# A change to a kernel

A Trainium2 kernel in raw Bass. Each change is traced through the code before it is run; then its result is given, and at the end why.

## The inputs

The reference program's inputs, by name, type and shape:

~~~text
L0_attn_x: float32 [2, 1024, 128]
L0_attn_Wq: float32 [128, 128]
L0_attn_bq: float32 [128]
L0_attn_Wk: float32 [128, 128]
L0_attn_bk: float32 [128]
L0_attn_Wv: float32 [128, 128]
L0_attn_bv: float32 [128]
L0_attn_Wa: float32 [16, 128]
L0_attn_ba: float32 [16]
L0_attn_Wb: float32 [16, 128]
L0_attn_bb: float32 [16]
L0_attn_conv_q: float32 [128, 1, 4]
L0_attn_conv_k: float32 [128, 1, 4]
L0_attn_conv_v: float32 [128, 1, 4]
L0_attn_Wo: float32 [128, 128]
L0_attn_bo: float32 [128]
L0_ffn_w_gate: float32 [352, 128]
L0_ffn_w_up: float32 [352, 128]
L0_ffn_w_down: float32 [128, 352]
L1_attn_Wqkv: float32 [128, 384]
L1_attn_bqkv: float32 [384]
L1_attn_Wproj: float32 [128, 128]
L1_attn_bproj: float32 [128]
L1_ffn_gate_w: float32 [128, 8]
L1_ffn_sh_gate: float32 [128, 256]
L1_ffn_sh_up: float32 [128, 256]
L1_ffn_sh_down: float32 [256, 128]
L1_ffn_rt_gate: float32 [8, 128, 256]
L1_ffn_rt_up: float32 [8, 128, 256]
L1_ffn_rt_down: float32 [8, 256, 128]
~~~

## The kernel

This version passes the check below. Parts that the changes do not touch are left out, as marked.

~~~python
import concourse.bass as bass
from concourse import mybir
from contextlib import ExitStack
F32 = mybir.dt.float32
BF16 = mybir.dt.bfloat16
I32 = mybir.dt.int32
ALU = mybir.AluOpType
ACT = mybir.ActivationFunctionType
AX = mybir.AxisListType
BATCH, SEQ, D = 2, 1024, 128
TOKENS = BATCH * SEQ
P = 128
TILES = TOKENS // P
# ... lines 14 to 21 left out
EXPERTS = 8
SLOTS = TILES + EXPERTS - 1
# ... lines 24 to 26 left out
class Chain:
    def __init__(self, eng, sem):
        self.eng, self.sem, self.n = eng, sem, 0
    def mark(self, instruction):
        instruction.then_inc(self.sem, 1)
        self.n += 1
        return self.n
    def link(self, instruction):
        self.mark(instruction)
        self.eng.wait_ge(self.sem, self.n)
class Kernel:
    def __init__(self, nc, ctx):
        self.nc, self.ctx, self.stage = nc, ctx, 0
        self.x = self.sb("residual", [P, TILES, D])
        self.stats = self.sb("ln_stats", [P, TILES, 6])
        self.eps = self.sb("ln_eps", [P, 1])
        self.ident = self.sb("ident", [P, P])
# ... lines 44 to 48 left out
    def tile_stats(self, first, count):
        for t in range(first, first + count):
            ins = self.nc.vector.bn_stats(self.stats[:, t, :], self.x[:, t, :])
        return ins
    def sb(self, name, shape, dt=F32, ctx=None):
        return (ctx or self.ctx).enter_context(self.nc.sbuf_tensor(name, shape, dt))
    def ps(self, name, shape, dt=F32, ctx=None):
        return (ctx or self.ctx).enter_context(self.nc.psum_tensor(name, shape, dt))
    def sem(self, name):
        if self.stage_sems is None:
            return self.ctx.enter_context(self.nc.semaphore(name))
        self.stage_sems.append(self.nc.alloc_semaphore(name=name))
        return self.stage_sems[-1]
# ... lines 62 to 68 left out
def keep_busy(k, bank, count):
    for _ in range(count):
        k.nc.tensor.matmul(bank, k.ident[:, :], k.ident[:, :].unsqueeze(1).to_broadcast([P, BANK // P, P]), start=True, stop=True)
class Norm:
    def __init__(self, k, tag, ctx, xn=None):
        self.k, self.nc = k, k.nc
        self.stats = k.stats
# ... lines 76 to 99 left out
    def on_vector_apply(self, dve, at=0, count=TILES):
# ... lines 101 to 107 left out
    def __init__(self, k, tag, width, ctx, spare=None):
# ... lines 109 to 111 left out
        self.scale = k.sb(f"q_scale{tag}", [P, 2, self.nb], ctx=ctx)
# ... lines 113 to 121 left out
    def on_vector(self, ch, src, slot, s_y, halves=False):
        nc, xs, magic = self.nc, self.xs[:, :], self.magic[:, slot, :]
        ch.link(nc.vector.tensor_reduce(self.amax, self.blocks(src), AX.X, ALU.max, apply_absolute_value=True))
# ... lines 125 to 132 left out
        at = [self.half(s) for s in range(2)]
# ... lines 134 to 136 left out
    def on_gpsimd_round(self, slot, at=slice(None)):
# ... lines 138 to 144 left out
class Prepare:
# ... lines 146 to 164 left out
    def on_gpsimd(self, pool):
# ... lines 166 to 168 left out
        nc.gpsimd.affine_select(out=k.ident[:, :], in_=k.ident[:, :], compare_op=ALU.not_equal, fill=1.0,
                                base=0, pattern=[[-1, P]], channel_multiplier=1).then_inc(k.s_ident, 1)
# ... lines 171 to 176 left out
        nc, ch = self.nc, Chain(dve, self.s_dve)
# ... lines 178 to 202 left out
def fp4_ffn(k, tag, a, moe=None, delta=None, causal=None):
# ... lines 204 to 209 left out
    with ExitStack() as ctx:
# ... lines 211 to 218 left out
        gu = k.ps(f"gu{tag}", [P, 2, 2, BANK], ctx=ctx)
# ... lines 220 to 228 left out
        with nc.Block() as block:
# ... lines 230 to 305 left out
            def _(pe):
# ... lines 307 to 353 left out
                def project_last(s):
# ... lines 355 to 357 left out
                    for t, (o, n) in enumerate(KT):
                        ins = nc.tensor.matmul(y[:, s, 0:D], hqT[0:n, s, t, :], k.down_wT[0:n, t, :], start=False, stop=(t == len(KT) - 1),
                                               skip_group_check=True)
# ... lines 361 to 435 left out
HEADS = 16
DH = D // HEADS
TAPS = 4
CHUNK = 32
CHUNKS = SEQ // CHUNK
NC = BATCH * CHUNKS
PAIRS = CHUNK // 2
NORM_EPS = 1e-6
class Delta:
# ... lines 445 to 448 left out
        self.ones = k.sb("ones", [P, 1], ctx=ctx)
        self.pick = k.sb("pick", [P, DH, P], ctx=ctx)
        self.place = k.sb("place", [P, DH, P], ctx=ctx)
# ... lines 452 to 471 left out
    def on_gpsimd(self, pool):
# ... lines 473 to 478 left out
        nc.gpsimd.affine_select(out=heads(self.same_head), in_=heads(self.same_head), compare_op=ALU.is_ge, fill=0.0, base=0,
                                pattern=[[-DH, HEADS], [0, DH]], channel_multiplier=1).then_inc(self.s_mask, 1)
        pool.wait_ge(self.s_mask, 3)
        nc.gpsimd.affine_select(out=heads(self.same_head), in_=heads(self.same_head), compare_op=ALU.is_ge, fill=0.0,
                                base=DH - 1, pattern=[[DH, HEADS], [0, DH]], channel_multiplier=-1).then_inc(self.s_mask, 1)
# ... lines 484 to 524 left out
def delta_front(k, delta, kT, decay, nab, bv, qpad, qdiag, xnT):
# ... lines 526 to 528 left out
    GROUP = BANK // P
# ... lines 530 to 741 left out
def delta_scan(k, delta, hist, qT, kT, decay, nab, bv, s1, qpad, qdiag, xnT):
# ... lines 743 to 748 left out
    UNIT = BANK // 2
    with ExitStack() as ctx:
# ... lines 751 to 768 left out
        s_prod, s_sum, s_u, s_y, s_w, s_o1, s_o2, s_dec, s_added, s_state, s_kept = (
# ... lines 770 to 781 left out
        with nc.Block() as block:
# ... lines 783 to 912 left out
            def _(dve):
# ... lines 914 to 919 left out
                def weights(kind, p):
# ... lines 921 to 925 left out
                    if kind == OWN:
                        u = sums[:, kind, 2]
                        nc.vector.tensor_tensor(u, sums[:, kind, 1], bv[:, two, :], ALU.add).then_inc(s_ub, 1)
# ... lines 929 to 932 left out
                    nc.vector.tensor_tensor(wt[:, kind, 2, :], u[:, 1, :], wt[:, kind, 0, :], ALU.add).then_inc(s_w[kind], 1)
# ... lines 934 to 941 left out
                def join_through(p):
                    dve.wait_ge(s_o2[THROUGH], p + 1)
                    dve.wait_ge(s_added[THROUGH], p + 1)
                    nc.vector.tensor_tensor(hist[:, THROUGH, p], decayed[:, THROUGH], outer2[:, THROUGH], ALU.add).then_inc(s_state[THROUGH], 1)
# ... lines 946 to 967 left out
                nc.vector.tensor_scalar(delta.q_norm[:, 1, :], delta.q_norm[:, 0, :], NORM_EPS, None, ALU.add).then_inc(s_qn, 1)
                dve.wait_ge(s_qn, 1)
                nc.vector.reciprocal(delta.q_scale[:, :], delta.q_norm[:, 1, :])
def delta_starts(k, delta, hist, first, qT, qa, decay, s1, qw, z, zT, za, zw, spare):
# ... lines 972 to 977 left out
    with ExitStack() as ctx:
        ends = spare[:, 0:2 * BATCH * CHUNKS * DH // NC, :].rearrange("p t n -> p (t n)").rearrange(
# ... lines 980 to 982 left out
        S = k.sb("S", [P, 2, BATCH, P], ctx=ctx)
        psR = k.ps("psR", [P, 2, BANK // P, P], ctx=ctx)
        psS = k.ps("psS", [P, 2, BANK // P, P], ctx=ctx)
        s_qa = k.sem("s_qa")
        s_ends, s_fin, s_chain, s_R, s_T, s_S, s_z, s_cleared, s_early = (
            k.sem(n) for n in ("s_ends", "s_fin2", "s_chain", "s_R", "s_T", "s_S", "s_z", "s_first_cleared", "s_early"))
        by_chunk = hist[:, :, LAST].rearrange("p k e (b n) -> p k b n e", b=BATCH)
        with nc.Block() as block:
            @block.gpsimd
            def _(pool):
# ... lines 993 to 997 left out
                for kind in range(2):
                    nc.gpsimd.tensor_copy(ends[:, :, kind].rearrange("p n b e -> p b n e"), by_chunk[:, kind]).then_inc(s_ends, 1)
# ... lines 1000 to 1039 left out
            def _(dve):
# ... lines 1041 to 1047 left out
                for c in range(CHUNKS - 1):
# ... lines 1049 to 1053 left out
                    nc.vector.tensor_tensor(R[:, (c + 1) % 2], psR[:, c % 2, 0:BATCH],
                                            delta.same_head[:, :].unsqueeze(1).to_broadcast([P, BATCH, P]), ALU.mult).then_inc(s_R, 1)
# ... lines 1056 to 1059 left out
            def _(act):
                def spread(c):
# ... lines 1062 to 1068 left out
                    else:
                        for kind in range(2):
                            nc.scalar.copy(fin[:, c % RING, kind].rearrange("p b (h e) -> p b h e", e=DH),
                                           by_chunk[:, kind, :, c, :].unsqueeze(2).to_broadcast([P, BATCH, HEADS, DH])).then_inc(s_fin, 1)
                spread(0)
                spread(1)
                for c in range(CHUNKS):
# ... lines 1076 to 1080 left out
                    nc.scalar.copy(S[:, c % 2], psS[:, c % 2, 0:BATCH]).then_inc(s_S, 1)
                    if c - CHUNKS // 2 - 3 in EARLY_Z:
                        act.wait_ge(s_z, CHUNKS // 2)
                        nc.scalar.copy(*z_group(z, zT, c - CHUNKS // 2 - 3)).then_inc(s_early, 1)
def z_group(z, zT, c):
    at = slice(c * BANK // CHUNK, (c + 1) * BANK // CHUNK)
    return (zT[:, :, at].rearrange("p t n -> p n t"), z[:, c * BANK:(c + 1) * BANK].rearrange("p (n t) -> p n t", t=CHUNK))
def z_scaled(pool, k, zT, za, zw, decay, w1, c):
    at = slice(c * BANK // CHUNK, (c + 1) * BANK // CHUNK)
# ... lines 1090 to 1094 left out
def delta_out(k, delta, hist, first, z, kT, decay, w1, qw, zT, za, zw, oT, spare):
# ... lines 1096 to 1103 left out
    with ExitStack() as ctx:
        ps = k.ps("out_ps", [P, NB, 2, PAIRS, PERB], ctx=ctx)
        through = k.sb("through", [P, 2, LAST, DH, PERB], ctx=ctx)
        extra = spare[:, 0:8, :].rearrange("p t n -> p (t n)").rearrange("p (a q n) -> p a q n", a=2, q=PAIRS)
        s_joined = k.sem("s_joined")
        s_res, s_z, s_za, s_first, s_weighed, s_ready, s_dots, s_extra, s_o, s_copied, s_y = (
            k.sem(n) for n in ("s_dres", "s_zcopied", "s_za", "s_first", "s_weighed", "s_ready", "s_dots", "s_extra", "s_o", "s_ocopied", "s_y"))
# ... lines 1111 to 1115 left out
        with nc.Block() as block:
# ... lines 1117 to 1123 left out
            def _(pe):
# ... lines 1125 to 1134 left out
                def add_extra(n):
                    c = ORDER[n]
                    pe.wait_ge(s_extra, n + 1)
                    nc.tensor.matmul(ps[:, c, 0], k.ident[:, :], extra[:, n % 2], start=False, stop=True).then_inc(s_o, 1)
# ... lines 1139 to 1167 left out
            def _(dve):
                for n, c in enumerate(ORDER):
# ... lines 1170 to 1177 left out
                    nc.vector.tensor_tensor(first[:, 1:, :, at], first[:, 1:, :, at], through[:, n % 2], ALU.add).then_inc(s_joined, 1)
                    nc.vector.tensor_tensor(late, late, spread(by_pair(zT[:, :, :])[:, :, 1, at], PAIRS), ALU.mult).then_inc(s_weighed, 1)
                    if n >= 1:
                        dve.wait_ge(s_weighed, n + 1)
                        nc.vector.tensor_tensor(hist[:, 0, :, :, at], hist[:, 0, :, :, at], late, ALU.add).then_inc(s_ready, 1)
# ... lines 1183 to 1186 left out
                    nc.vector.tensor_tensor(extra[:, n % 2, 0], extra[:, n % 2, 0], za[:, 0, at], ALU.add).then_inc(s_extra, 1)
                for n, c in enumerate(ORDER):
                    dve.wait_ge(s_y, n + 1)
                    for t in range(PER_TILE * c, PER_TILE * (c + 1)):
                        ins = nc.vector.scalar_tensor_tensor(k.x[:, t, :], z[:, t * P:(t + 1) * P], delta.q_scale[:, t:t + 1], k.x[:, t, :],
                                                             ALU.mult, ALU.add)
                    ins.then_inc(s_res, 1)
                    dve.wait_ge(s_res, n + 1)
                    k.tile_stats(PER_TILE * c, PER_TILE)
            @block.scalar
            def _(act):
                for c in LATE_Z:
                    nc.scalar.copy(*z_group(z, zT, c)).then_inc(s_z, 1)
                for n, c in enumerate(ORDER):
                    act.wait_ge(s_o, n + 1)
                    to = oT[:, c * BANK:(c + 1) * BANK].rearrange("p (n q t) -> p t q n", t=2, q=PAIRS)
                    for t in range(2):
                        ins = nc.scalar.copy(to[:, t], ps[:, c, t])
# ... lines 1205 to 1210 stand in the diff
        self.shared_gu = k.sb("m_shared_gu", [P, 2, INNER], ctx=ctx)
        self.shared_down = k.sb("m_shared_down", [P, HALVES, D], ctx=ctx)
        self.gu = k.sb("m_gu", [P, EXPERTS, 2 * INNER], ctx=ctx)
        self.down = k.sb("m_down", [P, EXPERTS, HALVES * D], ctx=ctx)
        self.not_yet = k.sb("m_not_yet", [P, P], ctx=ctx)
# ... lines 1216 to 1225 stand in the diff
        self.s_w, self.s_c = k.sem("s_mw"), k.sem("s_mc")
        self.LOADS = 7
    def on_sync(self, k, sp, w):
# ... lines 1229 to 1232 left out
        for m, name in enumerate(("rt_gate", "rt_up")):
            sp.dma_start(self.gu[:, :, m * INNER:(m + 1) * INNER], w[name].rearrange("e p i -> p e i")).then_inc(self.s_w, 16)
        sp.dma_start(self.down[:, :, :].rearrange("p e (t c) -> p e t c", c=D),
# ... lines 1236 to 1250 stand in the diff
    return dram.rearrange("(p t) c -> p t c", t=TILES)
def moe_ffn(k, moe, rows_dram, result_dram, tag, out=None):
    nc = k.nc
    NB = TOKENS // BANK
    GROUP = BANK // P
    ET = [P, EXPERTS, TILES]
    with ExitStack() as ctx:
        f = lambda name, shape, dt=F32: k.sb(f"{name}{tag}", shape, dt, ctx=ctx)
        ln = Norm(k, tag, ctx)
        xnT = f("xnT", [P, TOKENS])
        xs = f("xs", [P, TILES, D])
# ... lines 1262 to 1276 stand in the diff
        rowsT, silu, h, hT = f("rowsT", [P, 2, P]), f("r_silu", [P, 2, INNER]), f("r_h", [P, 2, INNER]), f("r_hT", [P, 2, INNER])
        back = f("back", [P, TILES, D])
        bank = k.ps(f"m_bank{tag}", [P, 8, BANK], ctx=ctx)
        shared_gu = bank[:, 0:4, :].rearrange("p (h m) c -> p h m c", m=2)
        shared_y = bank[:, 4:6, :]
        logits, counts, numbers = bank[:, 6, :], bank[:, 7, :], bank[:, 6, 0:2 * SLOTS]
        gu, tph, y, tpx = bank[:, 0:2, :], bank[:, 2:4, :], bank[:, 4:6, :], bank[:, 6:8, :]
        names = ("s_ndve", "s_ntp", "s_xnT", "s_lg", "s_top", "s_score", "s_hot", "s_cnt", "s_rdve", "s_xs", "s_kept", "s_slot", "s_number", "s_lane",
                 "s_found", "s_filled", "s_source", "s_target", "s_which", "s_sgu", "s_ssilu", "s_sh", "s_sy", "s_sres")
        (s_ndve, s_tp, s_xnT, s_lg, s_top, s_score, s_hot, s_cnt, s_dve, s_xs, s_kept, s_slot, s_number, s_lane, s_found, s_filled, s_source,
         s_target, s_which, s_sgu, s_ssilu, s_sh, s_sy, s_sres) = (k.sem(f"{n}{tag}") for n in names)
        names = ("s_added", "s_tx", "s_xT", "s_rgu", "s_rsilu", "s_rh", "s_th", "s_hT", "s_ry", "s_rres", "s_stored", "s_out")
        s_added, s_tx, s_xT, s_gu, s_silu, s_h, s_th, s_hT, s_y, s_res, s_stored, s_out = (k.sem(f"{n}{tag}") for n in names)
        s_rows = [k.sem(f"s_rows{j}{tag}") for j in range(SLOTS)]
        s_back = [k.sem(f"s_back{n}{tag}") for n in range(4)]
        te = logits[:, 0:TILES * EXPERTS].rearrange("p (t e) -> p t e", e=EXPERTS)
        within, totals = (counts[:, n * BANK // 2:n * BANK // 2 + TILES * EXPERTS].rearrange("p (e t) -> p e t", t=TILES) for n in range(2))
# ... lines 1294 to 1299 stand in the diff
                for g in range(NB):
                    sp.wait_ge(s_xs, GROUP * (g + 1))
                    sp.dma_start(by_partition(rows_dram)[:, GROUP * g:GROUP * (g + 1), :], xs[:, GROUP * g:GROUP * (g + 1), :]).then_inc(s_kept, 16)
                sp.wait_ge(s_stored, 16 * SLOTS)
                for g in range(4):
                    sp.dma_start(back[:, 4 * g:4 * g + 4, :], by_partition(result_dram[0:TOKENS, :])[:, 4 * g:4 * g + 4, :]).then_inc(s_back[g], 16)
                if out is not None:
                    for g in range(4):
                        sp.wait_ge(s_added, g + 1)
                        sp.dma_start(out.rearrange("b (t p) c -> p (b t) c", p=P)[:, 4 * g:4 * g + 4, :], k.x[:, 4 * g:4 * g + 4, :]
                                     ).then_inc(s_out, 16)
# ... lines 1311 to 1319 stand in the diff
                    nc.gpsimd.indirect_dma_start(out=rows[:, j, :], out_offset=None, in_=rows_dram[:, :],
                                                 in_offset=bass.IndirectOffsetOnAxis(ap=source[:, j:j + 1], axis=0)).then_inc(s_rows[j], 16)
                pool.wait_ge(s_target, 1)
                for j in range(SLOTS):
                    pool.wait_ge(s_res, j + 1)
                    nc.gpsimd.indirect_dma_start(out=result_dram[:, :],
                                                 out_offset=bass.IndirectOffsetOnAxis(ap=target[:, j:j + 1], axis=0),
                                                 in_=results[:, j, :], in_offset=None).then_inc(s_stored, 16)
            @block.tensor
            def _(pe):
                def turn(g):
                    for t in range(GROUP * g, GROUP * (g + 1)):
                        pe.wait_ge(ln.s_xn, t + 1)
                        ins = nc.tensor.transpose(shared_gu[:, g // 2, g % 2, (t % GROUP) * P:(t % GROUP + 1) * P], ln.xn[:, t, :], k.ident[:, :])
                    ins.then_inc(s_tp, 1)
                def route(g):
                    pe.wait_ge(s_xnT, g + 1)
                    for t in range(GROUP * g, GROUP * (g + 1)):
                        ins = nc.tensor.matmul(logits[:, t * EXPERTS:(t + 1) * EXPERTS], xnT[:, t * P:(t + 1) * P],
                                               moe.router[:, :], start=True, stop=True)
                    ins.then_inc(s_lg, 1)
                def count():
                    pe.wait_ge(s_hot, 1)
                    hot = flat(onehot[:, :, :])
                    for n, to in enumerate((moe.not_yet, moe.ones)):
                        ins = nc.tensor.matmul(counts[:, n * BANK // 2:n * BANK // 2 + TILES * EXPERTS], to[:, :], hot, start=True, stop=True)
                    ins.then_inc(s_cnt, 1)
# ... lines 1347 to 1354 stand in the diff
                    return nc.tensor.matmul(shared_gu[:, half, m, :], moe.shared_gu[:, m, half * P:(half + 1) * P],
                                            xnT[:, c * BANK:(c + 1) * BANK], start=True, stop=True)
                def shared_gate_up(c, half):
# ... lines 1358 to 1362 left out
                def shared_project(c):
# ... lines 1364 to 1366 left out
                    for t in range(GROUP):
                        for half in range(HALVES):
                            ins = nc.tensor.matmul(shared_y[:, c % 2, t * D:(t + 1) * D], shared_hT[:, half, t * P:(t + 1) * P],
                                                   moe.shared_down[:, half, :], start=(half == 0), stop=(half == HALVES - 1))
                    ins.then_inc(s_sy, 1)
                def to_columns(j):
# ... lines 1373 to 1377 left out
                    nc.tensor.transpose(tpx[:, j % 2, 0:P], rows[:, j, :], k.ident[:, :]).then_inc(s_tx, 1)
                def gate_up(j):
                    pe.wait_ge(s_xT, j + 1)
                    if j >= 2:
                        pe.wait_ge(s_h, j - 1)
                    else:
                        pe.wait_ge(s_sh, HALVES * NB)
                    nc.tensor.matmul(gu[:, j % 2, :], rowsT[:, j % 2, :], moe.gu[:, bass.ds(owner[j], 1), :],
                                     start=True, stop=True).then_inc(s_gu, 1)
                def turn_h(j):
                    pe.wait_ge(s_h, j + 1)
                    if j >= 2:
                        pe.wait_ge(s_hT, j - 1)
                    for t in range(HALVES):
                        ins = nc.tensor.transpose(tph[:, j % 2, t * P:(t + 1) * P], h[:, j % 2, t * P:(t + 1) * P], k.ident[:, :])
                    ins.then_inc(s_th, 1)
                def down(j, e):
                    pe.wait_ge(s_hT, j + 1)
                    if j >= 2:
                        pe.wait_ge(s_res, j - 1)
                    else:
                        pe.wait_ge(s_sres, NB - 1 + j)
                    for t in range(HALVES):
                        ins = nc.tensor.matmul(y[:, j % 2, 0:D], hT[:, j % 2, t * P:(t + 1) * P],
                                               moe.down[:, bass.ds(e, 1), t * D:(t + 1) * D], start=(t == 0), stop=(t == HALVES - 1))
                    ins.then_inc(s_y, 1)
                def expert_of(j):
                    return pe.value_load(which[0:1, j:j + 1], min_val=0, max_val=EXPERTS - 1)
                keep_busy(k, shared_y[:, 0, :], 2)
                turn(0)
                turn(1)
                pe.wait_ge(moe.s_w, moe.LOADS * 16)
# ... lines 1410 to 1433 left out
                for j in range(SLOTS):
                    if j + 1 < SLOTS:
                        gate_up(j + 1)
                    if j + 2 < SLOTS:
                        to_columns(j + 2)
                        owner[j + 2] = expert_of(j + 2)
                    if j >= 1:
                        down(j - 1, owner.pop(j - 1))
# ... lines 1442 to 1449 stand in the diff
                    act.wait_ge(s_tx, j + 1)
                    if j >= 2:
                        act.wait_ge(s_gu, j - 1)
                    nc.scalar.copy(rowsT[:, j % 2, :], tpx[:, j % 2, 0:P]).then_inc(s_xT, 1)
                def hidden_columns(j):
# ... lines 1455 to 1457 left out
                    nc.scalar.copy(hT[:, j % 2, :], tph[:, j % 2, 0:INNER]).then_inc(s_hT, 1)
# ... lines 1459 to 1465 left out
                for g in range(NB):
                    act.wait_ge(s_tp, g + 1)
                    nc.scalar.copy(xnT[:, g * BANK:(g + 1) * BANK], shared_gu[:, g // 2, g % 2, :]).then_inc(s_xnT, 1)
# ... lines 1469 to 1473 left out
                shared_act(1)
                act.wait_ge(s_score, 1)
                for t in range(TILES):
# ... lines 1477 to 1483 stand in the diff
                columns(1)
                for j in range(SLOTS):
                    act.wait_ge(s_gu, j + 1)
                    if j >= 2:
                        act.wait_ge(s_h, j - 1)
                    nc.scalar.activation(silu[:, j % 2, :], gu[:, j % 2, 0:INNER], ACT.Silu).then_inc(s_silu, 1)
# ... lines 1490 to 1495 stand in the diff
                def shared_hidden(n):
                    dve.wait_ge(s_ssilu, n + 1)
                    if n >= 2:
# ... lines 1499 to 1501 left out
                def shared_residual(c):
                    dve.wait_ge(s_sy, c + 1)
                    xr = k.x[:, GROUP * c:GROUP * (c + 1), :].rearrange("p t c -> p (t c)")
                    nc.vector.scalar_tensor_tensor(xr, shared_y[:, c % 2, :], 0.5, xr, ALU.mult, ALU.add).then_inc(s_sres, 1)
                def chosen_expert():
                    dve.wait_ge(s_lg, NB)
                    nc.vector.tensor_reduce(top[:, :], te, AX.X, ALU.max).then_inc(s_top, 1)
                    dve.wait_ge(s_top, 1)
                    ch.link(nc.vector.tensor_tensor(eq[:, :, :], te, wide(top[:, :], [P, TILES, EXPERTS]), ALU.is_equal))
                    ch.link(nc.vector.tensor_tensor(ordered[:, :, :], eq[:, :, :],
                                                    moe.falling[:, :].unsqueeze(1).to_broadcast([P, TILES, EXPERTS]), ALU.mult))
                    ch.link(nc.vector.tensor_reduce(first[:, :], ordered[:, :, :], AX.X, ALU.max))
                    nc.vector.tensor_tensor(by_tile(onehot), ordered[:, :, :], wide(first[:, :], [P, TILES, EXPERTS]),
                                            ALU.is_equal).then_inc(s_hot, 1)
                def sorted_place():
# ... lines 1517 to 1542 stand in the diff
                    dve.wait_ge(s_filled, 1)
                    nc.vector.tensor_scalar(source[:, :], filled[:, :], -1.0, 0.0, ALU.add, ALU.max).then_inc(s_source, 1)
                def targets():
# ... lines 1546 to 1559 stand in the diff
                chosen_expert()
                for n in range(HALVES):
                    shared_hidden(n)
                sorted_place()
# ... lines 1564 to 1573 left out
                for j in range(SLOTS):
                    dve.wait_ge(s_silu, j + 1)
                    if j >= 2:
                        dve.wait_ge(s_th, j - 1)
                    nc.vector.tensor_tensor(h[:, j % 2, :], silu[:, j % 2, :], gu[:, j % 2, INNER:2 * INNER], ALU.mult).then_inc(s_h, 1)
                    if j >= 2:
                        result(j - 2)
# ... lines 1581 to 1593 stand in the diff
STORED = (((0, 2), (1, 3)), ((0, 3), (0, 1)))
GATHERED = (((0, 2), (0, 4)), ((2, 4), (0, 4)))
ROWS = [[slot for first, end in ranges for slot in range(first, end)] for ranges in STORED]
ORDER = [[rows[n] for first, end in ranges for n in range(first, end)] for rows, ranges in zip(ROWS, GATHERED)]
# ... lines 1598 to 1600 left out
SCALE = float(DH) ** -0.5
# ... lines 1602 to 1625 left out
    at, out = 0, []
# ... lines 1627 to 1631 left out
def half_of(u, half):
    out = []
    for j, par, f, o, n in pieces_of(u)[1]:
        low, high = (0, BANK) if half is None else (half * BANK // 2, (half + 1) * BANK // 2)
        low, high = max(o, low), min(o + n, high)
# ... lines 1637 to 1655 left out
def ring_table():
# ... lines 1657 to 1663 left out
    place = {x: n for n, x in enumerate(order)}
    return {x: (n % SLOTS_ST, order[n - SLOTS_ST] if n >= SLOTS_ST else None) for x, n in place.items()}
class CausalWeights:
    LOADS = 6
    def __init__(self, k, ctx):
# ... lines 1669 to 1671 left out
        self.wide = k.sb("c_wide", [P, 2, D], ctx=ctx)
        self.s_w = k.sem("s_cw")
    def on_sync(self, sp, w):
# ... lines 1675 to 1677 left out
        sp.dma_start(self.wide[:, 0, :], w["bqkv"][2 * D:].rearrange("(a n) -> a n", a=1).to_broadcast([P, D])).then_inc(self.s_w, 16)
        sp.dma_start(self.wide[:, 1, :], w["bproj"].rearrange("(a n) -> a n", a=1).to_broadcast([P, D])).then_inc(self.s_w, 16)
        sp.dma_start(self.proj[:, :], w["wproj"]).then_inc(self.s_w, 16)
def causal_attention(k, weights, parts_dram, tag="_c"):
# ... lines 1682 to 1686 left out
    with ExitStack() as ctx:
# ... lines 1688 to 1690 left out
        wqkv, wp, bias, wide = weights.qkv, weights.proj, weights.bias, weights.wide
# ... lines 1692 to 1704 left out
        ones = k.sb("c_ones", [PARTS, SEQ], BF16, ctx=ctx)
# ... lines 1706 to 1714 left out
        bank = k.ps("c_bank", [P, 8, BANK], ctx=ctx)
# ... lines 1716 to 1718 left out
        (s_ldve, s_t, s_xT, s_qk, s_hi, s_rest, s_mid, s_lo, s_v, s_vcopy, s_set, s_fill, s_bias, s_ones, s_fresh) = (
            k.sem(n) for n in ("s_cldve", "s_ct", "s_cxT", "s_qk", "s_hi", "s_rest", "s_mid", "s_lo", "s_v",
                               "s_vcopy", "s_cset", "s_cfill", "s_cbias", "s_cones", "s_cfresh"))
        s_out = k.sem("s_parts")
        s_gat = [k.sem(f"s_gather{g}") for g in range(len(GROUPS))]
        (s_mx, s_nm, s_neg, s_split, s_ms, s_tm, s_tme, s_row, s_st, s_pt, s_mk, s_av, s_ot, s_den, s_rec, s_bc, s_yn,
         s_y) = (
            k.sem(n) for n in ("s_mx", "s_nm", "s_neg", "s_split", "s_ms", "s_tm", "s_tme", "s_row", "s_st", "s_pt",
                               "s_mk", "s_av", "s_ot", "s_den", "s_crec", "s_bc", "s_yn", "s_cy"))
        s_yt = [k.sem("s_yt0"), k.sem("s_yt1")]
        s_sum = k.sem("s_csum")
# ... lines 1730 to 1738 left out
        def first_head(eng, m, b):
            eng.wait_ge(s_lo, 4 * b + m + 3)
            o = HALFP * b
            for slot in ORDER[m]:
                eng.dma_start((QA, KA)[m][o:o + DH, 0, :], parts[0:P:HEADS, m, slot, b * SEQ:(b + 1) * SEQ]).then_inc(s_gat[0], 16)
# ... lines 1744 to 1757 left out
        with nc.Block() as block:
            @block.sync
            def _(sp):
                sp.wait_ge(s_ones, 1)
                for b in range(BATCH):
                    o = HALFP * b + MAXROW
                    sp.dma_start(KA[o:o + PARTS, :, :], ones[:, :].unsqueeze(1).to_broadcast([PARTS, HEADS, SEQ])).then_inc(s_fill, 16)
# ... lines 1765 to 1806 left out
            def _(pool):
                nc.gpsimd.memset(ones[:, :], 1.0).then_inc(s_ones, 1)
# ... lines 1809 to 1820 left out
                for n, base in enumerate((0, HALFP, -HALFP)):
                    nc.gpsimd.affine_select(out=shifted[:, n, :], in_=zb[:, :], compare_op=ALU.not_equal, fill=1.0, base=base,
                                            pattern=[[-1, P]], channel_multiplier=1).then_inc(s_set, 1)
                    nc.gpsimd.affine_select(out=shifted[:, 3 + n, :], in_=zb[:, :], compare_op=ALU.is_ge, fill=MASKED, base=base,
                                            pattern=[[-1, P]], channel_multiplier=1).then_inc(s_set, 1)
# ... lines 1826 to 1834 left out
                def add_bias():
                    pool.wait_ge(s_w, 6 * 16)
                    pool.wait_ge(ln.s_xn, TILES)
                    nc.gpsimd.tensor_tensor(k.x[:, :, :], k.x[:, :, :], wide[:, 1, :].unsqueeze(1).to_broadcast([P, TILES, D]),
                                            ALU.add).then_inc(s_bias, 1)
                def split(h):
# ... lines 1841 to 1848 left out
                    nc.gpsimd.tensor_tensor(q[:, :, 0, :], nm, z, ALU.add).then_inc(s_split, 1)
                    pool.wait_ge(s_split, 4 * h + 2)
                    nc.gpsimd.tensor_tensor(lf, nm, q[:, :, 0, :], ALU.subtract).then_inc(s_split, 1)
                    pool.wait_ge(s_split, 4 * h + 3)
                    nc.gpsimd.tensor_tensor(q[:, :, 1, :], lf, z, ALU.add).then_inc(s_split, 1)
                    pool.wait_ge(s_split, 4 * h + 4)
                    nc.gpsimd.tensor_tensor(q[:, :, 2, :], lf, q[:, :, 1, :], ALU.subtract).then_inc(s_ms, 1)
                def causal(u):
                    _, pieces = pieces_of(u)
                    starts = [pieces[m][3] + P * (PLACE[pieces[m][0]] // 2 - pieces[m][2]) for m in MASKS[u % NST]]
                    if starts:
                        pool.wait_ge(s_pt, u + 1)
                        for n, at in enumerate(starts):
                            diag = PT[:, u % PRING, :, at:at + P]
                            ins = nc.gpsimd.affine_select(out=diag, in_=diag, compare_op=ALU.is_ge, fill=0.0, base=0,
                                                          pattern=[[0, BATCH], [1, P]], channel_multiplier=-1)
# ... lines 1865 to 1875 left out
            def _(dve):
# ... lines 1877 to 1879 left out
                def low(n):
                    dve.wait_ge(s_mid, n + 1)
                    hi, mid, lo = SLOT[n % 2]
                    nc.vector.tensor_tensor(part(n, lo), rest[:, n % RING, :], part(n, mid),
                                            ALU.subtract).then_inc(s_lo, 1)
                for n in range(NQK):
# ... lines 1886 to 1889 left out
                    nc.vector.scalar_tensor_tensor(rest[:, n % RING, :], bank[:, 4 + n % RING, :], bias[:, m:m + 1],
                                                   part(n, SLOT[m][0]), ALU.add, ALU.subtract).then_inc(s_rest, 1)
# ... lines 1892 to 1895 left out
                for g in range(4):
                    dve.wait_ge(s_v, g + 1)
                    b, j0 = g * 4 // QT, g * 4 % QT
                    nc.vector.tensor_tensor(V[:, b, j0:j0 + 4, :, 0:DH], bank[:, g, :].rearrange("p (j h d) -> p j h d", j=4, d=DH),
                                            wide[:, 0, :].rearrange("p (h d) -> p h d", d=DH).unsqueeze(1).to_broadcast([P, 4, HEADS, DH]),
                                            ALU.add).then_inc(s_vcopy, 1)
# ... lines 1902 to 1976 left out
            def _(pe):
# ... lines 1978 to 2008 left out
                def max_item(m):
# ... lines 2010 to 2015 left out
                    for n, end in zip(starts, starts[1:] + [HALFQ]):
                        i, spot = blocks[n]
# ... lines 2018 to 2101 left out
def build_program(nc, a, out):
    with ExitStack() as ctx:
# ... lines 2104 to 2112 left out
        moe = Moe(k, ctx)
# ... lines 2114 to 2149 left out
~~~

## The check

Each version is built for the chip and then run in the instruction-level simulator with its race detector on. The run must end, and the outputs must be finite and agree with the reference within bounds. A version can fail by a data race, a semaphore race, a deadlock, NaN or inf, wrong values, a read of memory that it has not written, or a refusal by the build. The simulator fills memory that was never written with NaN and refuses most reads of bytes that still belong to an earlier tile.

## Change 1, to the kernel above

~~~diff
--- before.py
+++ after.py
@@ -1205,6 +1205,9 @@
                     ins.then_inc(s_copied, 1)
 INNER = 256
 HALVES = INNER // P
+UNIT = 1.0 / P
+BELOW_HALF = 255.0 / 512.0
+TO_WHOLE = 1.5 * 2.0 ** 23
 class Moe:
     def __init__(self, k, ctx):
         self.router = k.sb("m_router", [P, EXPERTS], ctx=ctx)
@@ -1216,10 +1219,11 @@
         self.going = k.sb("m_going", [P, EXPERTS, TILES], ctx=ctx)
         self.ones = k.sb("m_ones", [P, P], ctx=ctx)
         self.falling = k.sb("m_falling", [P, EXPERTS], ctx=ctx)
-        self.full = k.sb("m_full", [P, TILES], ctx=ctx)
+        self.to_whole = k.sb("m_to_whole", [P, EXPERTS], ctx=ctx)
+        self.bounds = k.sb("m_bounds", [P, EXPERTS + 1], ctx=ctx)
         self.slot = k.sb("m_slot", [P, SLOTS], ctx=ctx)
-        self.edge = k.sb("m_edge", [P, SLOTS], ctx=ctx)
-        self.lane = k.sb("m_lane", [P, P], BF16, ctx=ctx)
+        self.slots = k.sb("m_slots", [P, SLOTS, TILES], BF16, ctx=ctx)
+        self.lanes = k.sb("m_lanes", [P, P, TILES], BF16, ctx=ctx)
         self.spare = k.sb("m_spare", [P, SLOTS], ctx=ctx)
         self.row = k.sb("m_row", [P, 1], ctx=ctx)
         self.ordinal = k.sb("m_ordinal", [P, TILES], BF16, ctx=ctx)
@@ -1236,15 +1240,22 @@
                      w["rt_down"].rearrange("e (t p) c -> p e t c", p=P)).then_inc(self.s_w, 16)
     def on_gpsimd(self, k, pool):
         nc = k.nc
-        nc.gpsimd.memset(self.ones[:, :], 1.0)
+        nc.gpsimd.memset(self.ones[:, :], UNIT)
+        nc.gpsimd.memset(self.to_whole[:, :], -TO_WHOLE)
+        nc.gpsimd.memset(self.bounds[:, :], 0.0)
         nc.gpsimd.memset(self.not_yet[:, :], 0.0).then_inc(self.s_c, 1)
         nc.gpsimd.memset(self.going[:, :, :], 1.0).then_inc(self.s_c, 1)
         pool.wait_ge(self.s_c, 2)
-        nc.gpsimd.affine_select(out=self.not_yet[:, :], in_=self.not_yet[:, :], compare_op=ALU.is_gt, fill=-1.0,
+        nc.gpsimd.affine_select(out=self.not_yet[:, :], in_=self.not_yet[:, :], compare_op=ALU.is_gt, fill=-UNIT,
                                 base=0, pattern=[[1, P]], channel_multiplier=-1)
         nc.gpsimd.memset(self.going[:, :, 0:1].rearrange("p e t -> p (e t)"), 0.0)
-        for t, base, step, by_partition in ((self.falling, EXPERTS, -1, 0), (self.full, 0, P, 0), (self.slot, 0, 1, 0), (self.edge, 0, P, 0),
-                                            (self.lane, 0, 1, 0), (self.spare, TOKENS + 1, P, 1), (self.row, 0, 1, TILES), (self.ordinal, 1, 1, 0)):
+        for t, base, step in ((self.slots, 0, 1), (self.lanes, -255, 4)):
+            ins = nc.gpsimd.iota(t[:, :, :], pattern=[[step, t.shape[1]], [0, TILES]], base=base, channel_multiplier=0,
+                                 allow_small_or_imprecise_dtypes=True)
+        ins.then_inc(self.s_c, 1)
+        pool.wait_ge(self.s_c, 3)
+        nc.gpsimd.tensor_scalar(self.lanes[:, :, :], self.lanes[:, :, :], 1.0 / 512.0, None, ALU.mult)
+        for t, base, step, by_partition in ((self.falling, EXPERTS, -1, 0), (self.slot, 0, 1, 0), (self.spare, TOKENS + 1, P, 1), (self.row, 0, 1, TILES), (self.ordinal, 1, 1, 0)):
             nc.gpsimd.iota(t[:, :], pattern=[[step, t.shape[1]]], base=base, channel_multiplier=by_partition,
                            allow_small_or_imprecise_dtypes=True)
 def by_partition(dram):
@@ -1262,15 +1273,15 @@
         shared_silu, shared_hT = f("sh_silu", [P, 2, BANK]), f("sh_hT", [P, 2, BANK])
         top, score, first, spot = (f(n, [P, TILES]) for n in ("top", "score", "first", "spot"))
         eq, ordered = f("eq", [P, TILES, EXPERTS]), f("ordered", [P, TILES, EXPERTS])
-        onehot, upto, rank, place, picked, more = (f(n, ET) for n in ("onehot", "upto", "rank", "place", "picked", "more"))
-        needed, ends, begins = (f(n, [P, EXPERTS]) for n in ("needed", "ends", "begins"))
+        onehot, upto, rank, place, picked = (f(n, ET) for n in ("onehot", "upto", "rank", "place", "picked"))
+        needed, ends, begins = f("needed", [P, EXPERTS]), moe.bounds[:, 1:], moe.bounds[:, 0:EXPERTS]
         ended = f("ended", [P, SLOTS, EXPERTS])
         owner, owner2 = f("owner", [P, SLOTS]), f("owner2", [P, SLOTS])
         which = f("which", [P, SLOTS], I32)
-        low, high, whole = f("low", [P, TILES]), f("high", [P, TILES]), f("whole", [P, TILES], I32)
-        in_slot = f("in_slot", [P, TILES, SLOTS])
-        number = f("number", [P, TILES, 2, SLOTS], BF16)
-        in_lane = f("in_lane", [P, TILES, P], BF16)
+        low, high = f("low", [P, TILES], BF16), f("high", [P, TILES], BF16)
+        in_slot = f("in_slot", [P, SLOTS, TILES], BF16)
+        number = f("number", [P, 2, SLOTS, TILES], BF16)
+        in_lane = f("in_lane", [P, P, TILES], BF16)
         filled, vacant = f("filled", [P, SLOTS]), f("vacant", [P, SLOTS])
         source, target = f("source", [P, SLOTS], I32), f("target", [P, SLOTS], I32)
         rows, results = f("rows", [P, SLOTS, D]), f("results", [P, SLOTS, D])
@@ -1294,6 +1305,7 @@
         flat = lambda ap: ap.rearrange("p e t -> p (e t)")
         by_tile = lambda t: t[:, :, :].rearrange("p e t -> p t e")
         wide = lambda t, shape: t.unsqueeze(2).to_broadcast(shape)
+        group_of_x = lambda g: k.x[:, 4 * g:4 * g + 4, :].rearrange("p t c -> p (t c)")
         with nc.Block() as block:
             @block.sync
             def _(sp):
@@ -1311,9 +1323,6 @@
                     sp.wait_ge(s_out, 4 * 16)
             @block.gpsimd
             def _(pool):
-                pool.wait_ge(s_slot, 1)
-                nc.gpsimd.tensor_tensor(number[:, :, 1, :], in_slot[:, :, :], wide(moe.ordinal[:, :], [P, TILES, SLOTS]), ALU.mult
-                                        ).then_inc(s_number, 1)
                 pool.wait_ge(s_kept, 16 * NB)
                 pool.wait_ge(s_source, 1)
                 for j in range(SLOTS):
@@ -1347,8 +1356,8 @@
                 def token_numbers():
                     pe.wait_ge(s_number, 2)
                     for t in range(TILES):
-                        pe.wait_ge(s_lane, t // GROUP + 1)
-                        ins = nc.tensor.matmul(numbers, in_lane[:, t, :], number[:, t].rearrange("p a s -> p (a s)"),
+                        pe.wait_ge(s_lane, t // (TILES // 2) + 1)
+                        ins = nc.tensor.matmul(numbers, in_lane[:, :, t], number[:, :, :, t].rearrange("p a s -> p (a s)"),
                                                start=(t == 0), stop=(t == TILES - 1))
                     ins.then_inc(s_found, 1)
                 def shared_product(c, half, m):
@@ -1442,8 +1451,17 @@
                     turn_h(j)
                 down(SLOTS - 1, owner.pop(SLOTS - 1))
                 if out is None:
+                    pe.wait_ge(s_h, SLOTS)
+                    pe.wait_ge(s_hT, SLOTS)
+                    for g in range(4):
+                        nc.tensor.matmul(bank[:, g, :], k.ident[:, :], group_of_x(g), start=True, stop=False, skip_group_check=True)
+                    pe.wait_ge(s_res, SLOTS)
                     pe.wait_ge(s_stored, 16 * SLOTS)
-                    keep_busy(k, gu[:, 0, :], 5)
+                    keep_busy(k, bank[:, 4, :], 3)
+                    for g in range(4):
+                        pe.wait_ge(s_back[g], 16)
+                        nc.tensor.matmul(bank[:, g, :], k.ident[:, :], back[:, 4 * g:4 * g + 4, :].rearrange("p t c -> p (t c)"),
+                                         start=False, stop=True, skip_group_check=True).then_inc(s_added, 1)
             @block.scalar
             def _(act):
                 def columns(j):
@@ -1477,7 +1495,7 @@
                     nc.scalar.activation(xs[:, t, :], ln.xn[:, t, :], ACT.Identity, scale=score[:, t:t + 1]).then_inc(s_xs, 1)
                 shared_act(2)
                 act.wait_ge(s_slot, 1)
-                nc.scalar.activation(number[:, :, 0, :], in_slot[:, :, :], ACT.Identity, scale=moe.row[:, 0:1]).then_inc(s_number, 1)
+                nc.scalar.activation(number[:, 0], in_slot[:, :, :], ACT.Identity, scale=moe.row[:, 0:1]).then_inc(s_number, 1)
                 for n in range(HALVES + 1, NB * HALVES):
                     shared_act(n)
                 columns(0)
@@ -1490,6 +1508,10 @@
                     if j + 2 < SLOTS:
                         columns(j + 2)
                     hidden_columns(j)
+                if out is None:
+                    for g in range(4):
+                        act.wait_ge(s_added, g + 1)
+                        nc.scalar.copy(group_of_x(g), bank[:, g, :])
             @block.vector
             def _(dve):
                 ch = Chain(dve, s_dve)
@@ -1517,26 +1539,24 @@
                     dve.wait_ge(s_cnt, 1)
                     dve.wait_ge(s_hot, 1)
                     ch.link(nc.vector.tensor_tensor_scan(flat(upto[:, :, :]), flat(moe.going[:, :, :]), flat(totals), 0.0, ALU.mult, ALU.add))
+                    ch.mark(nc.vector.tensor_scalar(needed[:, :], upto[:, :, TILES - 1], BELOW_HALF, TO_WHOLE, ALU.add, ALU.add))
                     ch.mark(nc.vector.tensor_tensor(rank[:, :, :], upto[:, :, :], within, ALU.add))
-                    ch.link(nc.vector.tensor_tensor(more[:, :, :], wide(upto[:, :, TILES - 1], ET),
-                                                    moe.full[:, :].unsqueeze(1).to_broadcast(ET), ALU.is_gt))
-                    ch.link(nc.vector.tensor_reduce(needed[:, :], more[:, :, :], AX.X, ALU.add))
-                    ch.link(nc.vector.tensor_tensor_scan(ends[:, :], moe.ones[:, 0:EXPERTS], needed[:, :], 0.0, ALU.mult, ALU.add))
-                    ch.link(nc.vector.tensor_tensor(begins[:, :], ends[:, :], needed[:, :], ALU.subtract))
-                    ch.link(nc.vector.scalar_tensor_tensor(place[:, :, :], wide(begins[:, :], ET), float(P), rank[:, :, :], ALU.mult, ALU.add))
+                    ch.link(nc.vector.tensor_tensor_scan(ends, needed[:, :], moe.to_whole[:, :], 0.0, ALU.add, ALU.add))
+                    ch.link(nc.vector.scalar_tensor_tensor(place[:, :, :], wide(begins, ET), -BELOW_HALF, rank[:, :, :], ALU.add, ALU.add))
                     ch.link(nc.vector.tensor_tensor(picked[:, :, :], place[:, :, :], onehot[:, :, :], ALU.mult))
                     ch.link(nc.vector.tensor_reduce(spot[:, :], by_tile(picked), AX.X, ALU.add))
                 def slot_and_lane():
-                    ch.link(nc.vector.tensor_copy(whole[:, :], spot[:, :]))
-                    ch.link(nc.vector.tensor_scalar(whole[:, :], whole[:, :], -P, None, ALU.bitwise_and))
-                    ch.link(nc.vector.tensor_copy(high[:, :], whole[:, :]))
+                    ch.link(nc.vector.tensor_scalar(high[:, :], spot[:, :], TO_WHOLE, -TO_WHOLE, ALU.add, ALU.add))
+                    nc.vector.tensor_tensor(in_slot[:, :, :], moe.slots[:, :, :], high[:, :].unsqueeze(1).to_broadcast([P, SLOTS, TILES]),
+                                            ALU.is_equal).then_inc(s_slot, 1)
                     ch.link(nc.vector.tensor_tensor(low[:, :], spot[:, :], high[:, :], ALU.subtract))
-                    nc.vector.tensor_tensor(in_slot[:, :, :], wide(high[:, :], [P, TILES, SLOTS]),
-                                            moe.edge[:, :].unsqueeze(1).to_broadcast([P, TILES, SLOTS]), ALU.is_equal).then_inc(s_slot, 1)
-                    for t in range(TILES):
-                        ins = nc.vector.tensor_scalar(in_lane[:, t, :], moe.lane[:, :], low[:, t:t + 1], None, ALU.is_equal)
-                        if t % GROUP == GROUP - 1:
-                            ins.then_inc(s_lane, 1)
+                    dve.wait_ge(s_slot, 1)
+                    nc.vector.tensor_tensor(number[:, 1], in_slot[:, :, :], moe.ordinal[:, :].unsqueeze(1).to_broadcast([P, SLOTS, TILES]),
+                                            ALU.mult).then_inc(s_number, 1)
+                    for g in range(2):
+                        at = slice(g * TILES // 2, (g + 1) * TILES // 2)
+                        nc.vector.tensor_tensor(in_lane[:, :, at], moe.lanes[:, :, at], low[:, at].unsqueeze(1).to_broadcast(
+                            [P, P, TILES // 2]), ALU.is_equal).then_inc(s_lane, 1)
                 def sources():
                     dve.wait_ge(s_found, 1)
                     nc.vector.tensor_reduce(filled[:, :], numbers.rearrange("p (a s) -> p s a", a=2), AX.X, ALU.add).then_inc(s_filled, 1)
@@ -1546,14 +1566,14 @@
                     ch.link(nc.vector.scalar_tensor_tensor(vacant[:, :], filled[:, :], 0.0, moe.spare[:, :], ALU.is_equal, ALU.mult))
                     nc.vector.scalar_tensor_tensor(target[:, :], filled[:, :], -1.0, vacant[:, :], ALU.add, ALU.add).then_inc(s_target, 1)
                 def slot_experts():
-                    ch.link(nc.vector.tensor_tensor(ended[:, :, :], ends[:, :].unsqueeze(1).to_broadcast([P, SLOTS, EXPERTS]),
+                    ch.link(nc.vector.tensor_tensor(ended[:, :, :], ends.unsqueeze(1).to_broadcast([P, SLOTS, EXPERTS]),
                                                     wide(moe.slot[:, :], [P, SLOTS, EXPERTS]), ALU.is_le))
                     ch.link(nc.vector.tensor_reduce(owner[:, :], ended[:, :, :], AX.X, ALU.add))
                     ch.link(nc.vector.tensor_scalar(owner2[:, :], owner[:, :], EXPERTS - 1.0, None, ALU.min))
                     nc.vector.tensor_copy(which[:, :], owner2[:, :]).then_inc(s_which, 1)
                 def result(j):
                     dve.wait_ge(s_y, j + 1)
-                    nc.vector.tensor_copy(results[:, j, :], y[:, j % 2, 0:D]).then_inc(s_res, 1)
+                    nc.vector.tensor_scalar(results[:, j, :], y[:, j % 2, 0:D], 0.5, None, ALU.mult).then_inc(s_res, 1)
                 ln.on_vector_stats(Chain(dve, s_ndve))
                 ln.on_vector_rstd(dve)
                 ln.on_vector_apply(dve)
@@ -1581,13 +1601,14 @@
                 result(SLOTS - 2)
                 result(SLOTS - 1)
                 for g in range(4):
-                    dve.wait_ge(s_back[g], 16)
-                    xr = k.x[:, 4 * g:4 * g + 4, :].rearrange("p t c -> p (t c)")
-                    nc.vector.scalar_tensor_tensor(xr, back[:, 4 * g:4 * g + 4, :].rearrange("p t c -> p (t c)"), 0.5, xr,
-                                                   ALU.mult, ALU.add).then_inc(s_added, 1)
                     if out is None:
                         dve.wait_ge(s_added, g + 1)
-                        k.tile_stats(4 * g, 4)
+                        for t in range(4 * g, 4 * g + 4):
+                            nc.vector.bn_stats(k.stats[:, t, :], bank[:, g, (t % 4) * D:(t % 4 + 1) * D])
+                    else:
+                        dve.wait_ge(s_back[g], 16)
+                        nc.vector.tensor_tensor(group_of_x(g), group_of_x(g), back[:, 4 * g:4 * g + 4, :].rearrange("p t c -> p (t c)"),
+                                                ALU.add).then_inc(s_added, 1)
 QT = SEQ // P
 PARTS = 3
 SLOT = ((1, 0, 2), (0, 2, 1))
~~~

### Trace

1. Hunks in order.
 - Constants `UNIT`, `BELOW_HALF`, `TO_WHOLE`.
 - `Moe` tiles: `full`, `edge`, `lane` go; `to_whole`, `bounds`, `slots`, `lanes` come.
 - `on_gpsimd`: counting matrices scaled by 1/128, two 3-D iotas, a third `s_c` step.
 - `moe_ffn` tiles: `more`, `whole` go; `low`, `high`, `in_slot`, `number`, `in_lane` become bf16, tile index innermost; `ends`, `begins` become views of `moe.bounds`.
 - Pool: the `number` product goes.
 - PE: `token_numbers` waits on halves; for `out is None`, `bank[:, 0:4]` receives x plus back.
 - ScalarE: `number[:, 0]`; copies of banks 0 to 3 into `k.x`.
 - VectorE: `sorted_place`, `slot_and_lane`, `result`, and the tail with `bn_stats` from PSUM.

2. Does the scaled count still give the expert ranges? `not_yet[p,i]` is -1/128 where p >= i, so `rank` is (tokens strictly before)/128. `needed` is count/128 + 255/512 + 1.5·2^23, where the fp32 spacing is 1. Count 0 gives 0.498, which rounds to 0; count 1 gives 0.506, to 1; 128 gives 1.498, to 1; 129 gives 1.506, to 2. These are ceilings, offset by TO_WHOLE. The scan does (needed + state) - TO_WHOLE, integers below 2^24, exact. `bounds[:, 0]` is zeroed by `memset(self.bounds[:, :], 0.0)`, and `ends` fills columns 1 to 8, so `begins[e]` is `ends[e-1]`. Values hold.

3. Does slot and lane separation hold? `spot` is slot + lane/128 - 255/512. Lane 0 gives slot - 0.498; lane 127 gives slot + 0.494. Rounding returns the slot. `low` is (4·lane - 255)/512, an odd numerator of magnitude at most 255, eight significant bits, exact in bf16. `lanes` runs -255 to 253 in steps of 4, then is divided by 512, exact too. `row` reaches 127·16 = 2032, exact in bf16; `ordinal` is 1 to 16. The equalities match.

4. Are the pool writes in order? `lanes` is written by iota, incremented to `s_c` 3, waited for, then scaled in place. `memset(going[..., 0])` still follows the wait at 2. The `-UNIT` select follows that wait as well. `slots` and `lanes` have names with writers before use; the waits between the blocks are in omitted lines. Nothing fails here.

5. Dependences inside `sorted_place`, all on VectorE with one Chain. `upto` is linked (wait). Then `ch.mark(... needed ...)` with no wait, then `ch.mark(... rank ...)` with no wait, then `ch.link(nc.vector.tensor_tensor_scan(ends, needed[:, :], moe.to_whole[:, :], ...))`. `mark` only increments; `link` waits after its own instruction. If `upto` leaves n = v, `needed` makes v+1, `rank` v+2, and the scan is issued with the last wait at v. Is `needed` known complete when the scan reads it? No wait at v+1 stands between them. The Trainium skill (VectorE, the DRAIN section) states that the pipeline flush does not make a same-engine read-after-write safe, and that a semaphore is one remedy; it also records that one intervening DVE op removed the stale read on silicon. `rank` is such an op, so silicon would probably give the right value, but no semaphore orders the pair for a race detector. In the old code `rank` was read only after later links, so its bare mark was covered; `needed` was linked. This is an unordered read after write.

6. `place` reads `ends` and `rank` after the scan's link, whose wait is v+3, covering both. `high` is linked before `in_slot` and `low`; `low` is linked before `in_lane`; `dve.wait_ge(s_slot, 1)` precedes `number[:, 1]`. Those close.

7. Does `number` have both halves before the matmuls? ScalarE increments `s_number` once after `s_slot`, VectorE once; PE waits for 2. The former Pool increment is gone and the new VectorE one replaces it, so the count is 2. `s_lane` now goes 1, 2; PE waits for t//8 + 1, at t = 0 for 1, at t = 8 for 2, at t = 15 for 2. `number[:, :, :, t]` has slot step 16 and a step 23·16, so it merges to 46 columns. It closes.

8. The PE tail, `out is None`. Banks 0 and 1 were `gu`, read by `silu` and `h`; `s_h` at SLOTS = 23 means all those reads ended. Banks 2 and 3 were `tph`; `s_hT` at 23 covers them. `k.x` was last updated by `shared_residual`; `down(1)` waited for `s_sres` at NB = 4. `keep_busy` on bank 4 follows `s_res` at 23, so `y` is drained. The second matmul per bank adds `back` after `s_back[g]` reaches 16, and each bank holds a single open group. These orders hold.

9. Who reads bank g after `s_added` is g+1? ScalarE: `act.wait_ge(s_added, g + 1)` then `nc.scalar.copy(group_of_x(g), bank[:, g, :])`. VectorE: `dve.wait_ge(s_added, g + 1)` then four `bn_stats` on `bank[:, g, ...]`, all 128 partitions. Does anything order the two engines? For g = 0 both are released by the same increment; for g = 3 again both by the same one. Neither increments anything for the other. The Trainium skill (PSUM) says ScalarE and VectorE on one bank and quadrant at once raise PSUM_COLLISION, reads against reads included, with wrong data returned. All four quadrants of each of four banks are exposed.

10. Other remaining places: the ScalarE write of `k.x` group g follows PE's last read of that group, through `s_added`. `result` now scales by 0.5 before the scatter, and both tails add `back` unscaled, so values agree. The `else` branch keeps the VectorE increments of `s_added` for the sync store. No wait lacks an incrementer, and no deadlock appears.

11. Weighing. Arithmetic and counts hold. Two orderings do not: the scan reads `needed` without a wait after its write, met first and on every schedule, and ScalarE and VectorE read the same PSUM banks released by one increment. Both are of the same class, accesses that nothing orders. The remaining doubt is whether same-engine order with an op between, and read-against-read on a bank, are tolerated by the detector. The forecast is a data race.

Verdict before the run: it fails with a data race (chance of passing: 20 in 100).

### Result

The version failed with a data race.

~~~text
RaceCondition: Single-core race (core 0)
READ(needed_m1) without proper synchronization with prior op WRITE(needed_m1) which is DVE instruction #725, but this READ is only synchronized with DVE instructions through #724.
Prior Instruction I-5933 : DVE TensorScalarPtr wait:S[s_rdve_m1]>=4 out=[dt.float32@needed_m1_set:[[8, 128], [1, 8]]] in=[dt.float32@upto_m1_set+15:[[128, 128], [16, 8]], 0.498046875, 12582912] op0=AluOpType.add reverse0=False op1=AluOpType.add reverse1=False apply_transpose=False is_tensor_scalar_addr=False is_scalar_tensor_tensor=False is_tensor_tensor_scan=False negate_second_output=False  update:S[s_rdve_m1]++1
Current Instruction I-5935 : DVE TensorScalarPtr out=[dt.float32@m_bounds_set+1:[[9, 128], [1, 8]]] in=[dt.float32@needed_m1_set:[[8, 128], [1, 8]], 0, dt.float32@m_to_whole_set:[[8, 128], [1, 8]]] op0=AluOpType.add reverse0=False op1=AluOpType.add reverse1=False apply_transpose=False is_tensor_scalar_addr=False is_scalar_tensor_tensor=True is_tensor_tensor_scan=True negate_second_output=False  update:S[s_rdve_m1]++1
~~~

## Trying a fix

Step 5 found it. The message's prior write, DVE #725 (I-5933), is `needed`; I-5935 is the `ends` scan, whose DVE knowledge stops at #724. A repair can put a wait on the increment of `needed` before that scan; a link at its write supplies it.

~~~diff
--- before.py
+++ after.py
@@ -1540,5 +1540,5 @@
                     dve.wait_ge(s_hot, 1)
                     ch.link(nc.vector.tensor_tensor_scan(flat(upto[:, :, :]), flat(moe.going[:, :, :]), flat(totals), 0.0, ALU.mult, ALU.add))
-                    ch.mark(nc.vector.tensor_scalar(needed[:, :], upto[:, :, TILES - 1], BELOW_HALF, TO_WHOLE, ALU.add, ALU.add))
+                    ch.link(nc.vector.tensor_scalar(needed[:, :], upto[:, :, TILES - 1], BELOW_HALF, TO_WHOLE, ALU.add, ALU.add))
                     ch.mark(nc.vector.tensor_tensor(rank[:, :, :], upto[:, :, :], within, ALU.add))
                     ch.link(nc.vector.tensor_tensor_scan(ends, needed[:, :], moe.to_whole[:, :], 0.0, ALU.add, ALU.add))
~~~

The link increments once, as the mark did, so every later count stands; its wait now precedes both `rank` and the scan. `rank` stays covered by the scan's own link before `place` reads it. No memory or semaphore is added. The other printed VectorE reads after writes in the changed lines have waits. What remains is step 9's pair of PSUM readers: two reads conflict in no data, so the detector probably accepts them, and a fault hidden in left-out lines is the smaller doubt. Chance of passing: 85 in 100.

The patched version failed with a data race.

~~~text
PsumBankConflict: PSUM bank conflict (core 0): Activation READ(m_bank_m1) and the earlier DVE READ(m_bank_m1) both use PSUM bank 0, partitions 0-31, and nothing orders them: the earlier instruction is DVE instruction #804 and engine Activation is only synchronized with DVE instructions through #800. Two engines may not access one 2048-byte PSUM bank within the same 32-partition quadrant at the same time, reads included and whether or not their bytes overlap (here partitions 0-127 on DVE and 0-127 on Activation): the bank is one single-ported RAM per partition and the hardware does not arbitrate. On trn2 the NEFF runs to completion and NRT reports TRAINIUM_NC_ERROR_TYPE_PSUM_COLLISION (NRT_EXEC_COMPLETED_WITH_ERR, code 1004), a colliding read can return corrupted data and a colliding Activation or DVE write is mostly dropped; measured for every pairing of a PE write, an Activation read or write and a DVE read or write in one block, clean across quadrants and across banks. Order the two with a semaphore wait, or put them on different banks. (neuron-cc's scheduler fences such pairs, in 
~~~

### A second try, on top of the first

The first cause was right: the race on `needed` is gone, and step 9's fault, which it hid, now shows. The message, cut at its end, names Activation's READ of `m_bank_m1` and DVE #804 on bank 0, while Activation knows DVE only through #800. For g = 0 both engines wait for `s_added` 1: VectorE runs four `bn_stats` on `bank[:, 0]`, likely #801 to #804, and ScalarE copies the same bank. Neither waits for the other, and the same holds for banks 1 to 3. The change's two new tail loops set it off. A repair can order the two readers of each bank. `s_out` is used in the printed code only where `out` is given, so here ScalarE's copy can raise it and VectorE can wait for it; the statistics still come from PSUM.

~~~diff
--- before.py
+++ after.py
@@ -1512,5 +1512,5 @@
                     for g in range(4):
                         act.wait_ge(s_added, g + 1)
-                        nc.scalar.copy(group_of_x(g), bank[:, g, :])
+                        nc.scalar.copy(group_of_x(g), bank[:, g, :]).then_inc(s_out, 1)
             @block.vector
             def _(dve):
@@ -1604,4 +1604,5 @@
                     if out is None:
                         dve.wait_ge(s_added, g + 1)
+                        dve.wait_ge(s_out, g + 1)
                         for t in range(4 * g, 4 * g + 4):
                             nc.vector.bn_stats(k.stats[:, t, :], bank[:, g, (t % 4) * D:(t % 4 + 1) * D])
~~~

ScalarE raises `s_out` to g + 1 only when its copy of bank g is complete, and VectorE reads that bank after it; each engine visits a bank once, so all four pairs are ordered. ScalarE waits only for PE here, so no cycle arises. The count reaches 4, and the printed wait for 64 stands in the other branch. No semaphore or memory is added. The remaining risk is a third fault in the later branch or the final values. Chance of passing: 88 in 100.

The patched version passed the check.

The run confirms both cures in the simulator; nothing was run on a chip. Each bank now has one reader at a time, and what goes is the overlap of its two readers, which was the hazard. The first link also makes `rank` wait for `needed`, which it does not read; marking `rank` ahead of it would spare that. The guess in the first fix's forecast that "the detector probably accepts" the two reads was false: the detector refused them.

## Why change 1 failed

The code and the first message give the first rule: `mark` only increments, `link` also waits, and the detector counts a VectorE read as ordered after an earlier VectorE write only when a wait or an explicit drain has covered that write. Before the change `needed` was linked, and `rank` had links after its bare mark before `place` read it.

The second rule is the Trainium skill's (PSUM): two engines may not be in one bank and quadrant at once, reads included. A shared release orders each reader after the writer, not the readers against each other. Before the change the tail's additions and statistics were all on VectorE and read `back` and `k.x`, so no PSUM bank had two readers there.

Harm on a chip from the first fault is unclear. The section that step 5 cites says the flush does not make a same-engine read-after-write safe. It also measured that one intervening DVE op removed the stale reads it tried, and `rank` intervenes here. This pair was not run on a chip.

The trace in hindsight. Steps 5 and 9 decided it, and both hold: step 5 named the first fault and step 9 the one behind it, which the first run never reached.

Step 1 is wrong in a detail that decides nothing: `number` and `in_lane` were bf16 before the change, and `low` and `high` keep their shape, so only `low`, `high` and `in_slot` become bf16, and only `in_slot`, `number` and `in_lane` move the tile index innermost. Step 4 rests partly on left-out lines for the waits between blocks. Both doubts of step 11 are settled: the detector refuses an unwaited same-engine read even with an op between, and it refuses two engines' unordered reads of one bank.

To carry over. When a linked chain on one engine is shortened or reordered, check for each bare `mark` that a wait reaching its count stands before the first reader of its output, even when another instruction lies between. When two engines access the same 32-partition quadrant of one PSUM bank, order them against each other even if both only read; a shared wait for the writer does not do that.
